# A change to a kernel

A Trainium2 kernel in Tile. Each change is traced through the code before it is run; then its result is given, and at the end why.

## The inputs

From the reference program:

~~~python
kernel_name = 'mk_adj_preln_d4_adj_128_24b017'
~~~

The reference program's inputs, by name, type and shape:

~~~text
x: float32 [2708, 128]
adj: float32 [2708, 2708]
L0_gnn_W1: float32 [128, 128]
L0_gnn_b1: float32 [128]
L0_gnn_W2: float32 [128, 128]
L0_gnn_b2: float32 [128]
L1_gnn_W: float32 [128, 128]
L1_gnn_a: float32 [1, 256]
L2_gnn_W_self: float32 [128, 128]
L2_gnn_W_neigh: float32 [128, 128]
L3_gnn_kernel: float32 [128, 128]
L3_gnn_bias: float32 [128]
~~~

## The kernel

This version passes the check below. Parts that the changes do not touch are left out, as marked.

~~~python
from contextlib import ExitStack
import concourse.bass as bass
import concourse.tile as tile
from concourse import mybir
from concourse.masks import make_identity
from concourse._compat import with_exitstack
F32 = mybir.dt.float32
U32 = mybir.dt.uint32
BF16 = mybir.dt.bfloat16
AF = mybir.ActivationFunctionType
ALU = mybir.AluOpType
AX = mybir.AxisListType
PSUM = bass.MemoryType.PSUM
DRAM = bass.MemoryType.DRAM
P = 128
TOPK = 4
PER = P - 3
BIG = float(2**23)
# ... lines 19 to 35 left out
):
    nc = tc.nc
    N, D = x.shape
    assert D == P
    T = -(-N // P)
    TAIL = N - (T - 1) * P
    KBS = [(k0, min(512, N - k0)) for k0 in range(0, N, 512)]
    NKB = len(KBS)
    GROUPS = [(t, min(t + 4, T)) for t in range(0, T, 4)]
    L0_RES = 5
    TAIL_RES = 6
    def width(t):
        return TAIL if t == T - 1 else P
    def cols(t):
        return slice(t * P, t * P + width(t))
    consts = ctx.enter_context(tc.tile_pool(name="consts", bufs=1))
    keep = ctx.enter_context(tc.tile_pool(name="keep", bufs=1))
    small = ctx.enter_context(tc.tile_pool(name="small", bufs=2))
    lay = ctx.enter_context(tc.tile_pool(name="lay", bufs=1))
    big_open = ExitStack()
    big = big_open.enter_context(tc.tile_pool(name="big", bufs=4))
    dram = ctx.enter_context(tc.tile_pool(name="dram", bufs=1, space=DRAM))
    ps_s = ctx.enter_context(tc.tile_pool(name="ps_s", bufs=2, space=PSUM))
    ps_a = ctx.enter_context(tc.tile_pool(name="ps_a", bufs=1, space=PSUM))
    def pin(ins):
        return tc.keep_in_program_order(ins)
# ... lines 62 to 67 left out
    resident = {}
# ... lines 69 to 73 left out
            c = resident[i] = pools["res"].tile([P, N + 1], F32, name=f"res{i}")
# ... lines 75 to 103 left out
    xs = keep.tile([P, T, D], F32, name="xs")
# ... lines 105 to 118 left out
    def give(i, b):
        box, k = places.pop((i, b))
        (free if box is held else free_late).append((box, k))
    def load_columns(c):
        t0, t1 = COLS[c]
        b, o = t0 // 4, P * (t0 % 4)
        w = min(t1 * P, N) - t0 * P
        runs = []
        for i in range(t0, T - 1):
            if (i, b) not in places:
                places[i, b] = take(i, b)
            box, k = places[i, b]
# ... lines 131 to 134 left out
        for box, k, tiles in runs:
# ... lines 136 to 143 left out
    def load_uppers(c):
        t0, t1 = COLS[c]
        e = t1 * P
        for i in range(t0, min(t1, T - 1)):
# ... lines 148 to 154 left out
            if i == LAST_ROWS:
                uppers["last"] = big.tile([P, N + 1], F32, name="upper", tag="big")
# ... lines 157 to 162 left out
    for t0, t1 in ((0, 4), (4, 12), (12, T - 1)):
# ... lines 164 to 169 left out
    ident = consts.tile([P, P], F32, name="ident")
# ... lines 171 to 177 left out
    def load_w(name, w):
        t = consts.tile([P, P], F32, name=name)
        nc.gpsimd.dma_start(t, w)
        return t
    def load_b(name, b):
        t = consts.tile([P, P], F32, name=name)
# ... lines 184 to 190 left out
    a_nat = consts.tile([P, 2], F32, name="a_nat")
    with nc.allow_non_contiguous_dma(reason="256 elements"):
        nc.gpsimd.dma_start(
            a_nat, bass.AP(tensor=l1_a.tensor, offset=l1_a.offset, ap=[[1, P], [P, 2]])
        )
    ident_b = consts.tile([P, P], BF16, name="ident_b")
    nc.vector.tensor_copy(ident_b, ident)
# ... lines 198 to 214 stand in the diff
    nc.vector.memset(at_place[:, :3], -1.0)
    nc.vector.memset(at_place[:, DUP], -1.0)
    nc.vector.memset(at_place[:, P + 2 :], float(PER))
    at_tile = consts.tile([P, T], F32, name="at_tile")
    nc.gpsimd.iota(at_tile, [[1, T]], base=0, channel_multiplier=0, allow_small_or_imprecise_dtypes=True)
    own_id = consts.tile([P, T], F32, name="own_id")
    nc.gpsimd.iota(own_id, [[0, T]], base=0, channel_multiplier=1, allow_small_or_imprecise_dtypes=True)
    vals = consts.tile([P, 5, T], BF16, name="vals")
    nc.vector.tensor_copy(vals[:, 0, :], own_id)
    nc.vector.tensor_copy(vals[:, 1, :], at_tile)
    empty = consts.tile([P, 5, T], BF16, name="empty")
    nc.vector.memset(empty, 0.0)
    for v, first, fill in ((1, 3, float(P // 2)), (2, 2, -1e5)):
        nc.gpsimd.affine_select(
            out=empty[:, v, :], in_=empty[:, v, :], pattern=[[0, T]],
            compare_op=ALU.is_ge, fill=fill, base=-first, channel_multiplier=1,
        )
        nc.gpsimd.affine_select(
            out=empty[:, v, :], in_=empty[:, v, :], pattern=[[-PER, T]],
            compare_op=ALU.is_ge, fill=fill, base=N + 2, channel_multiplier=-1,
# ... lines 235 to 254 left out
    def acc(b):
        return ps_a.tile([P, 512], F32, name=f"acc{b}")
    def warm(p, n):
        for _ in range(n):
# ... lines 259 to 263 left out
    def span(g):
        return slice(GROUPS[g][0] * P, min(GROUPS[g][1] * P, N))
    def layernorm_relu(dst, g):
        t0, t1 = GROUPS[g]
        n = t1 - t0
        st = small.tile([P, 4, 6], F32, name="ln_st")
        mv = small.tile([P, 4, 2], F32, name="ln_mv")
        rs = small.tile([P, 4], F32, name="ln_rs")
# ... lines 272 to 276 left out
        nm = small.tile([P, 4], F32, name="ln_nm")
# ... lines 278 to 280 left out
        for t in range(t0, t1):
            o = t - t0
            nc.scalar.activation(
# ... lines 284 to 286 left out
                scale=rs[:, o : o + 1],
# ... lines 288 to 303 left out
    def transposed(dst, src, g, copy=evacuate):
        t0, t1 = GROUPS[g]
        p = ps_s.tile([P, 512], F32, name="ps")
        for t in range(t0, t1):
            o = (t - t0) * P
            nc.tensor.transpose(
                p[:, o : o + width(t)], src[: width(t), t, :], ident[: width(t), : width(t)]
            )
        copy(dst[:, span(g)], p[:, : span(g).stop - span(g).start])
    def node_product(srcT, w, g, use, behind=False):
        t0, t1 = GROUPS[g]
        p = ps_s.tile([P, 4, P], F32, name="ps")
# ... lines 316 to 326 left out
    def aggregate(y, done, more=None, kept=0, back=1, first=1):
        out = [acc(b) for b in range(NKB)]
        last = T - pools["n"]
# ... lines 330 to 364 left out
    NG = len(GROUPS)
# ... lines 366 to 374 left out
    def normed0(g):
        t0, t1 = GROUPS[g]
        n = t1 - t0
        st = small.tile([P, 4, 6], F32, name="ln_st")
        mv = small.tile([P, 4, 2], F32, name="ln_mv")
        rs = small.tile([P, 4], F32, name="ln_rs")
        nm = small.tile([P, 4], F32, name="ln_nm")
# ... lines 382 to 387 left out
    def relu0(g):
        t0, t1 = GROUPS[g]
        n = t1 - t0
        mv, rs, nm = scales0[g]
# ... lines 392 to 404 left out
        t0, t1 = GROUPS[g]
# ... lines 406 to 413 left out
        t0, t1 = GROUPS[g]
        for x_, (dst, w) in enumerate(((y1, w1), (hw2, w2))):
# ... lines 416 to 429 left out
    totals = lay.tile([P, N], F32, name="totals", tag="U")
# ... lines 431 to 436 left out
            sums[c] = ps_s.tile([P, 512], F32, name="ps")
# ... lines 438 to 451 left out
        t0, t1 = COLS[c]
        p = ps_s.tile([P, 512], F32, name="ps")
# ... lines 454 to 478 left out
        t0, t1 = COLS[c]
# ... lines 480 to 491 left out
        t0, t1 = COLS[c]
# ... lines 493 to 499 left out
    def product(i, b, last=False):
        if not s1:
            s1.extend(acc(x_) for x_ in range(NKB))
        k0, n = KBS[b]
# ... lines 504 to 521 left out
        for x_, (lhs, rhs, o) in enumerate(parts_):
# ... lines 523 to 550 left out
        free_late.extend((more, k) for k in range(5))
    AHEAD = {0: 2, 1: 2, 2: 3, 3: 4, 4: 4}
    for c in range(len(COLS) - 2):
        t0, t1 = COLS[c]
# ... lines 555 to 565 left out
        for x_, (i, b) in enumerate(steps):
# ... lines 567 to 587 left out
    for x_, (i, b) in enumerate(steps):
# ... lines 589 to 607 left out
        t0, t1 = GROUPS[g]
        p = ps_s.tile([P, 4, P], F32, name="ps")
# ... lines 610 to 619 left out
        t0, t1 = GROUPS[g]
        p = ps_s.tile([P, 512], F32, name="ps")
# ... lines 622 to 641 left out
        t0, t1 = GROUPS[g]
# ... lines 643 to 656 left out
    for x_ in range(NKB + 3):
# ... lines 658 to 668 left out
    res = l0.enter_context(tc.tile_pool(name="l0_res", bufs=1))
    pools.update(res=res_rows, n=L0_RES)
# ... lines 671 to 675 left out
    LATE = T - 5
    strips = []
    nc.vector.memset(top_v[:, T - 1, :], 0.0)
    def strip(t):
# ... lines 680 to 682 left out
        if t > LATE:
            return lay.tile([P, N], F32, name=f"strip{t}", tag="UZ"[t - LATE - 1])
# ... lines 685 to 715 left out
    near_u = res.tile([P, T, TOPK], U32, name="near_u")
# ... lines 717 to 721 left out
        nc.vector.scalar_tensor_tensor(u, u, float(T), q, op0=ALU.mult, op1=ALU.add)
# ... lines 723 to 731 left out
    pin(nc.vector.tensor_scalar(sim, sim, 0.0, None, op0=ALU.max))
    nc.scalar.activation(sim, sim, AF.Ln, bias=d2_eps)
    nc.scalar.activation(sim, sim, AF.Exp, scale=0.5)
    nc.scalar.activation(sim, sim, AF.Exp, scale=-0.5)
# ... lines 736 to 742 left out
    nc.scalar.activation(dinv2, deg2s, AF.Exp, scale=-0.5)
# ... lines 744 to 747 left out
        resident[i] = chunk(i)
    for t0, t1 in ((0, 9), (9, 17), (17, T)):
# ... lines 750 to 767 left out
    rep = consts.tile([P, P], F32, name="rep")
    wrow = consts.tile([P, P], F32, name="wrow")
    p = ps_s.tile([P, 512], F32, name="ps")
    pin(nc.tensor.transpose(p[:, :P], wg, ident))
    nc.vector.tensor_copy(wgT, p[:, :P])
    p = ps_s.tile([P, 512], F32, name="ps")
# ... lines 774 to 782 left out
    simd = res.tile([P, T, TOPK], F32, name="simd")
    nc.vector.tensor_tensor(
        simd, sim, dinv2[:, :, None].to_broadcast([P, T, TOPK]), ALU.mult
    )
    near_p = res.tile([P, 1], U32, name="near_p")
    simd_p = res.tile([P, 1], F32, name="simd_p")
    nc.vector.memset(near_p, 0)
    nc.vector.memset(simd_p, 0.0)
    for k in range(TOPK):
        for dst, src in ((near_p, near_u), (simd_p, simd)):
            nc.scalar.dma_start(dst[32 * k : 32 * k + TAIL, :], src[:TAIL, T - 1, k : k + 1])
    four_w = res.tile([P, 32], F32, name="four_w")
    nc.vector.tensor_tensor(four_w, ident[:, 0:32], ident[:, 32:64], ALU.add)
    nc.vector.tensor_tensor(four_w, four_w, ident[:, 64:96], ALU.add)
    nc.vector.tensor_tensor(four_w, four_w, ident[:, 96:128], ALU.add)
    def gathered(idx):
        g = res.tile([P, D], F32, name="gath", bufs=23)
        nc.gpsimd.indirect_dma_start(
            out=g[: idx.shape[0], :],
            out_offset=None,
            in_=ydr[:, :],
# ... lines 804 to 815 stand in the diff
            engine.scalar_tensor_tensor(
                xs[:, t, :],
                g,
                simd[:, t, k : k + 1],
                xs[:, t, :],
                op0=ALU.mult,
                op1=ALU.add,
            )
            engine = nc.vector if engine is nc.vector else dve
    def vec(name, n=T, dt=F32):
        return keep.tile([P, n], dt, name=name)
    u2T = lay.tile([P, N], F32, name="u2T", tag="U")
    h1 = lay.tile([P, T, D], F32, name="h1", tag="H")
    hT = lay.tile([P, N], F32, name="h1T", tag="T")
    row_all = lay.tile([P, N], F32, name="row_all", tag="Z")
    r_nat, c_nat = vec("r_nat"), vec("c_nat")
    nc.vector.memset(r_nat[:, T - 1 :], -1e30)
    nc.vector.memset(c_nat[:, T - 1 :], -1e30)
    def add_l0(t, p):
        w = width(t)
        nc.vector.scalar_tensor_tensor(
            xs[:w, t, :], p, dinv2[:w, t : t + 1], xs[:w, t, :], op0=ALU.mult, op1=ALU.add
        )
    def to_x1(g, s2):
# ... lines 840 to 846 stand in the diff
        k0, n = KBS[g]
        if not r_ps:
            r_ps.append(acc(0))
        transposed(hT, h1, g, nc.scalar.copy)
        p = ps_s.tile([P, 512], F32, name="ps")
        nc.tensor.matmul(p[:, :n], rep, hT[:, k0 : k0 + n], start=True, stop=True)
        nc.scalar.copy(row_all[:, k0 : k0 + n], p[:, :n])
        for t in range(t0, t1):
            nc.tensor.transpose(
# ... lines 856 to 890 stand in the diff
            c_ps.append(acc(1))
        for t in range(*GROUPS[g]):
            pin(
                nc.tensor.matmul(
# ... lines 895 to 911 stand in the diff
        if g >= NG - 2:
            complete.append(s2[g])
            return
        to_x1(g, s2)
        layernorm_relu(h1, g)
        for t in late[g]:
# ... lines 918 to 929 stand in the diff
        act.copy(u2T[:, k0 : k0 + n], s2[:, :n])
    for g in (E4, E5):
        p = ps_s.tile([P, 4, P], F32, name="ps")
        for t in range(*GROUPS[g]):
            pe.transpose(p[: width(t), t - GROUPS[g][0], :], u2T[:, cols(t)], ident)
        turned.append(p)
    def x1(g):
        for t in range(*GROUPS[g]):
            w = width(t)
            dve.scalar_tensor_tensor(
                xs[:w, t, :],
                turned[g - E4][:w, t - GROUPS[g][0], :],
                dinv2[:w, t : t + 1],
                xs[:w, t, :],
                op0=ALU.mult,
                op1=ALU.add,
            )
    stats = {
        g: tuple(
            small.tile([P, 4, *n], F32, name="ln_" + name)
            for name, n in (("st", (6,)), ("mv", (2,)), ("rs", ()), ("nm", ()))
# ... lines 951 to 1013 stand in the diff
    spare = l1.enter_context(tc.tile_pool(name="l1_spare", bufs=1))
    row_turn = [0]
    def rowtile(name):
        i = row_turn[0]
# ... lines 1018 to 1156 stand in the diff
    todo = here + [t for t in range(T) if t not in resident]
    assert len(here) == 4 + L0_RES
    def total_chunk(t, n):
        if t in resident:
            return resident.pop(t)
        if n < 2 or n > 10:
            tag = "YU"[n % 2]
            c = lay.tile([P, N], F32, name="chunk" + tag, tag=tag)
        elif n < 6:
            c = big.tile([P, N + 1], F32, name="chunk", tag="big")
        else:
            c = rowtile("chunk")
        w = width(t)
        pin(nc.sync.dma_start(c[:w, :N], adjT[t * P : t * P + w, :]))
        return c
    def total(x_):
        t = todo[x_]
        w = width(t)
        c = early.pop(t, None) or total_chunk(t, x_ - len(here))
        for half in range(2):
# ... lines 1177 to 1183 stand in the diff
                    start=(x_ == 0),
# ... lines 1185 to 1231 stand in the diff
    def signs_of(t):
        w = width(t)
        pin(
            nc.scalar.activation(
                sg[:w, :],
                row_all[:w, :],
                AF.Sign,
                bias=c_nat[:w, t : t + 1],
                accum_out=signs[:w, t : t + 1],
            )
        )
    src_u, rs = vec("src_u", dt=U32), vec("rs")
    ids = vec("ids")
    dve.tensor_copy(ids, sp[:, :T])
    dve.scalar_tensor_tensor(
        src_u, sp[:, T : 2 * T], float(P), ids, op0=ALU.mult, op1=ALU.add
    )
    dve.tensor_copy(rs, sp[:, 4 * T : 5 * T])
    dve.tensor_tensor(rs, sp[:, 3 * T : 4 * T], rs, ALU.add)
# ... lines 1251 to 1256 stand in the diff
            pin(
                nc.gpsimd.indirect_dma_start(
                    out=m[:, c],
                    out_offset=None,
                    in_=adjT[:, :],
                    in_offset=bass.IndirectOffsetOnAxis(ap=src_u[:, t : t + 1], axis=0),
                    element_offset=c.start,
                    bounds_check=N - 1,
                    oob_is_err=False,
                )
# ... lines 1267 to 1276 stand in the diff
    nc.scalar.activation(pw, rs, AF.Exp)
    nc.scalar.activation(nw, rs, AF.Exp, scale=0.01)
    nc.vector.tensor_scalar(kn, rs, cmx, None, op0=ALU.max)
    nc.scalar.activation(kn, kn, AF.Exp, scale=-0.99)
    for v, c in ((pw, 0), (nw, 1)):
# ... lines 1282 to 1284 left out
        dve.tensor_scalar(v[:, :1], v[:, :1], source[:, c : c + 1], None, op0=ALU.mult)
    wt = lay.tile([P, T, P], F32, name="wt", tag="U")
    nc.vector.tensor_copy(wt[:, :, 0], pw)
    nc.vector.tensor_copy(wt[:, :, 1], nw)
    below = spare.tile([P, 4, P], F32, name="below", tag="below")
# ... lines 1290 to 1298 stand in the diff
                p[:, o : o + P], kn[:, t : t + 1].to_broadcast([P, P]), ident, start=True, stop=True
            )
        for t in range(t0, t1):
            o = (t - t0) * P
            act.activation(
                wt[:, t, 2:],
                p[:, o + 2 : o + P],
                AF.Relu,
# ... lines 1307 to 1313 stand in the diff
        p = ps_s.tile([P, 4, P], F32, name="ps")
        for t in range(t0, t1):
            pe.matmul(p[: width(t), t - t0, :], hT[:, cols(t)], wg, start=True, stop=True)
        for a_, e_, n in ((t0, min(t1, T - 1), P), (max(t0, T - 1), t1, TAIL)):
            if a_ < e_:
                dve.tensor_copy(xw[:n, a_:e_, :], p[:n, a_ - t0 : e_ - t0, :])
    at_row = keep.tile([T, PER], F32, name="at_row")
    pe.transpose(sp[:T, 2 * P : 3 * P], kn, ident)
    act.copy(at_row, sp[:T, 2 * P + 2 : 2 * P + 2 + PER])
    pin(nc.sync.dma_start(knot_at.rearrange("(t f) c -> t (f c)", f=PER), at_row))
    signs_of(0)
    q, ahead_of = vec("q"), vec("ahead_of")
    pair_u, knot_u = vec("pair_u", dt=U32), vec("knot_u", dt=U32)
    around = keep.tile([P, T, 2], F32, name="around")
    dve.memset(around, 1.0)
    def row_places(t0, t1):
        q_, a_ = q[:, t0:t1], ahead_of[:, t0:t1]
        dve.tensor_scalar(q_, signs[:, t0:t1], 0.5, N / 2 - 0.25, op0=ALU.mult, op1=ALU.add)
        dve.tensor_scalar(q_, q_, BIG, None, op0=ALU.add)
        dve.tensor_scalar(q_, q_, -BIG, None, op0=ALU.add)
        dve.tensor_copy(knot_u[:, t0:t1], q_)
        dve.tensor_scalar(a_, q_, PER // 2 + 1.0, 1.0 / PER, op0=ALU.add, op1=ALU.mult)
        dve.tensor_scalar(a_, a_, BIG, None, op0=ALU.add)
        dve.tensor_scalar(a_, a_, -BIG, None, op0=ALU.add)
        dve.scalar_tensor_tensor(q_, a_, 3.0, q_, op0=ALU.mult, op1=ALU.add)
        dve.tensor_scalar(pair_u[:, t0:t1], q_, -1.0, None, op0=ALU.add)
    def knots_around(t):
        w = width(t)
        pin(
# ... lines 1343 to 1345 left out
                in_=knot_at[:, :],
                in_offset=bass.IndirectOffsetOnAxis(ap=knot_u[:w, t : t + 1], axis=0),
            )
        )
    def make_knots(t):
# ... lines 1351 to 1370 stand in the diff
                dve.tensor_copy(moving[t + 1][:2, k0 : k0 + n], o[:2, k0 : k0 + n])
        n = P if t < T - 1 else LAST
        for c in (slice(0, HALF), slice(HALF, N)) if t in (0, T - 2, T - 1) else (slice(0, N),):
            pin(nc.sync.dma_start(table[t * P : t * P + n, c], o[:n, c]))
    BATCHES = {5: (0, 8), 12: (8, 16), 18: (16, T)}
    unsigned = list(range(1, T))
    near = []
    for t in range(T):
        if t + 3 < T:
            fetch(t + 3)
        for _ in range(min(len(near), 3)):
            knots_around(near.pop(0))
        make_knots(t)
        for _ in range(2 if t in (3, 7) else 1):
            if unsigned:
                signs_of(unsigned.pop(0))
        if t in BATCHES:
            row_places(*BATCHES[t])
            near.extend(range(*BATCHES[t]))
        if t % 4 == 0 and t // 4 + 1 < NG:
# ... lines 1391 to 1395 left out
    act.activation(inv_s, hb, AF.Exp, scale=2.0, bias=forty)
# ... lines 1397 to 1407 left out
    dve.tensor_scalar(row_all, row_all, rmax, 0.99, op0=ALU.subtract, op1=ALU.mult)
    act.activation(row_all, row_all, AF.Exp, bias=forty)
# ... lines 1410 to 1412 left out
    big = ctx.enter_context(tc.tile_pool(name="big", bufs=5))
# ... lines 1414 to 1417 left out
    py = [acc(b) for b in range(NKB)]
# ... lines 1419 to 1463 left out
        for b, (k0, n) in enumerate(KBS):
# ... lines 1465 to 1473 left out
    for x_, t in enumerate(ORDER):
# ... lines 1475 to 1485 left out
        resident[i] = chunk(i)
# ... lines 1487 to 1490 left out
    pools.update(res=tl.enter_context(tc.tile_pool(name="t_res", bufs=1)))
    yT = lay.tile([P, N], F32, name="yT", tag="U")
    attended = lay.tile([P, T, D], F32, name="attended", tag="Y")
    for b, (k0, n) in enumerate(KBS):
# ... lines 1495 to 1518 left out
        k0, n = KBS[g]
# ... lines 1520 to 1527 left out
    def own(i):
# ... lines 1529 to 1540 left out
        k0, n = KBS[g]
# ... lines 1542 to 1564 left out
        k0, n = KBS[g]
# ... lines 1566 to 1606 left out
~~~

## The check

Each version is built for the chip and then run in the instruction-level simulator with its race detector on. The run must end, and the outputs must be finite and agree with the reference within bounds. A version can fail by a data race, a semaphore race, a deadlock, NaN or inf, wrong values, a read of memory that it has not written, or a refusal by the build. The simulator fills memory that was never written with NaN and refuses most reads of bytes that still belong to an earlier tile. Tile gives a tile its slot at its first write; tiles of one tag take their slots in the order in which the code first writes them, while other ready work may be reordered; a deadlock over slots is found when the kernel is built. The race detector takes semaphore waits and drains, with what follows from them, as order. Queue order serves between TensorE's matmuls and transposes, except in the row-tile case below; on another engine it does not order a compute instruction's write after an earlier compute instruction's read, whatever the distance. It also counts as data races, when nothing orders them, two engines on one PSUM bank and 32-partition quadrant, reads included; two matmuls from different row tiles of one tiling mode into one bank and quadrant; and two Pool instructions in which different Q7 cores both read or both write the same 16 partitions, the cores being counted from each operand's start partition. A wait on an engine's compute instruction covers its earlier compute instructions. Most reads of SBUF or PSUM bytes last written under another tensor's name are refused, padding included.

## Change 1, to the kernel above

~~~diff
--- before.py
+++ after.py
@@ -198,17 +198,14 @@
     ones_b = consts.tile([P, P], BF16, name="ones_b")
     nc.vector.memset(ones_b, 1.0)
     behind = consts.tile([P, T], F32, name="behind")
-    nc.gpsimd.iota(behind[:, : T - 1], [[-P, T - 1]], base=N - P + 1, channel_multiplier=0, allow_small_or_imprecise_dtypes=True)
-    nc.vector.memset(behind[:, T - 1 :], 1.0)
+    nc.gpsimd.iota(behind, [[-P, T]], base=N, channel_multiplier=-1, allow_small_or_imprecise_dtypes=True)
     forty = consts.tile([P, 1], F32, name="forty")
     nc.vector.memset(forty, 40.0)
-    tri = consts.tile([P, P], BF16, name="tri")
+    above = consts.tile([P, P], BF16, name="above")
     nc.gpsimd.affine_select(
-        out=tri, in_=ones_b, pattern=[[-1, P]], compare_op=ALU.is_ge, fill=0.0, base=0, channel_multiplier=1
+        out=above, in_=ones_b, pattern=[[1, P]], compare_op=ALU.is_ge, fill=0.0, base=-1, channel_multiplier=-1
     )
     pick = ident[:, 0:2]
-    minus_b = consts.tile([P, 32], BF16, name="minus_b")
-    nc.vector.memset(minus_b, -1.0)
     DUP = slice(P, P + 3)
     at_place = consts.tile([P, P + 3], F32, name="at_place")
     nc.gpsimd.iota(at_place[:, :P], [[1, P]], base=-2, channel_multiplier=0, allow_small_or_imprecise_dtypes=True)
@@ -804,12 +801,6 @@
             in_offset=bass.IndirectOffsetOnAxis(ap=idx, axis=0),
         )
         return g
-    def last_near():
-        g = gathered(near_p)
-        dve.tensor_scalar(four_w, four_w, simd_p, None, op0=ALU.mult)
-        p = ps_s.tile([P, 512], F32, name="ps")
-        pe.matmul(p[:TAIL, :P], four_w[:, :TAIL], g, start=True, stop=True)
-        return p
     def add_near(t, engine=nc.vector):
         for k in range(TOPK):
             g = gathered(near_u[:, t, k : k + 1])
@@ -840,7 +831,6 @@
         k0, n = KBS[g]
         nc.scalar.copy(u2T[:, k0 : k0 + n], s2[g][:, :n])
         node_product(u2T, None, g, add_l0)
-    own = keep.tile([P, T, P], BF16, name="own", tag="own")
     r_ps = []
     def terms(g):
         t0, t1 = GROUPS[g]
@@ -856,35 +846,6 @@
                 r_ps[0][: width(t), t : t + 1], row_all[:1, cols(t)], ident[:1, :1]
             )
         nc.vector.tensor_copy(r_nat[:, t0:t1], r_ps[0][:, t0:t1])
-    def row_sums(g):
-        t0, t1 = GROUPS[g]
-        prod = res.tile([P, 4, D], F32, name="prod")
-        dve.tensor_tensor(
-            prod[:, : t1 - t0, :],
-            h1[:, t0:t1, :],
-            wrow[:, None, :].to_broadcast([P, t1 - t0, D]),
-            ALU.mult,
-        )
-        return prod
-    def natural(g, prod):
-        t0, t1 = GROUPS[g]
-        e = min(t1, T - 1)
-        dve.tensor_reduce(r_nat[:, t0:e], prod[:, : e - t0, :], AX.X, ALU.add)
-        if e < t1:
-            dve.tensor_reduce(
-                r_nat[:TAIL, e:t1], prod[:TAIL, e - t0 : t1 - t0, :], AX.X, ALU.add
-            )
-    def as_row(g):
-        t0, t1 = GROUPS[g]
-        k0, n = KBS[g]
-        p = ps_s.tile([P, 512], F32, name="ps")
-        for t in range(t0, t1):
-            w = width(t)
-            o = (t - t0) * P
-            pe.transpose(
-                p[:, o : o + w], r_nat[:w, t : t + 1].to_broadcast([w, P]), ident[:w, :w]
-            )
-        return act.copy(row_all[:, k0 : k0 + n], p[:, :n])
     c_ps = []
     def column_terms(g):
         if not c_ps:
@@ -895,17 +856,6 @@
                     c_ps[0][: width(t), t : t + 1], hT[:, cols(t)], wga[:, 0:1], start=True, stop=True
                 )
             )
-    def own_tiles(g):
-        t0, t1 = GROUPS[g]
-        for c0, c1, w in ((t0, min(t1, T - 1), P), (max(t0, T - 1), t1, TAIL)):
-            n = c1 - c0
-            if n <= 0:
-                continue
-            rows_ = row_all[:w, c0 * P : c0 * P + n * w].rearrange("p (t f) -> p t f", f=w)
-            mine = r_nat[:w, c0:c1, None].to_broadcast([w, n, w])
-            o = own[:w, c0:c1, :w]
-            pin(nc.vector.tensor_tensor(o, rows_, mine, ALU.is_equal))
-            nc.vector.tensor_tensor(o, o, tri[:w, None, :w].to_broadcast([w, n, w]), ALU.mult)
     late = {0: (15,), 1: (16,), 2: (17,), 3: (18,)}
     complete = []
     def done_l0(g, s2):
@@ -918,12 +868,21 @@
             add_near(t, dve)
         if g:
             terms(g - 1)
-        if g == 2:
-            own_tiles(0)
     for t in range(15):
         add_near(t)
     aggregate(y2, done_l0, lambda i: spread(y2, nc.sync) if i == 4 else None, kept=4, back=5)
     E4, E5 = NG - 2, NG - 1
+    near_late = {
+        t: [gathered(near_u[:, t, k : k + 1]) for k in range(TOPK)] for t in (T - 3, T - 2)
+    }
+    last_four = gathered(near_p)
+    for t, gs in near_late.items():
+        for k, g in enumerate(gs):
+            pin(
+                nc.gpsimd.scalar_tensor_tensor(
+                    xs[:, t, :], g, simd[:, t, k : k + 1], xs[:, t, :], op0=ALU.mult, op1=ALU.add
+                )
+            )
     turned = []
     for g, s2 in zip((E4, E5), complete):
         k0, n = KBS[g]
@@ -951,63 +910,133 @@
         )
         for g in (E4, E5)
     }
-    def moments(t):
-        st, mv, _, _ = stats[t // 4]
-        dve.bn_stats(st[:, t % 4, :], xs[:, t, :])
-        dve.bn_aggr(mv[:, t % 4, :], st[:, t % 4, :])
+    def moments(*tiles):
+        for t in tiles:
+            dve.bn_stats(stats[t // 4][0][:, t % 4, :], xs[:, t, :])
+        for t in tiles:
+            dve.bn_aggr(stats[t // 4][1][:, t % 4, :], stats[t // 4][0][:, t % 4, :])
     def roots(g):
         _, mv, rs, _ = stats[g]
         n = GROUPS[g][1] - GROUPS[g][0]
         act.activation(rs[:, :n], mv[:, :n, 1], AF.Sqrt, bias=ln_eps)
-    def normed(g):
+    def scales(g):
         _, mv, rs, nm = stats[g]
-        t0, t1 = GROUPS[g]
-        n = t1 - t0
+        n = GROUPS[g][1] - GROUPS[g][0]
         dve.reciprocal(rs[:, :n], rs[:, :n])
         dve.scalar_tensor_tensor(
             nm[:, :n], mv[:, :n, 0], -1.0, rs[:, :n], op0=ALU.mult, op1=ALU.mult
         )
-        for o in range(n):
-            last = nc.scalar.activation(
-                h1[:, t0 + o, :],
-                xs[:, t0 + o, :],
+    def normed(*tiles):
+        for t in tiles:
+            _, _, rs, nm = stats[t // 4]
+            o = t % 4
+            act.activation(
+                h1[:, t, :],
+                xs[:, t, :],
                 AF.Relu,
                 scale=rs[:, o : o + 1],
                 bias=nm[:, o : o + 1],
             )
-            pin(last)
-        return last
+    def natural(*tiles):
+        for t in tiles:
+            w = width(t)
+            prod = res.tile([P, D], F32, name="prod", bufs=2)
+            dve.scalar_tensor_tensor(
+                prod[:w, :],
+                h1[:w, t, :],
+                1.0,
+                wrow[:w, :],
+                op0=ALU.mult,
+                op1=ALU.mult,
+                accum_out=r_nat[:w, t : t + 1],
+            )
+    def rows_of(g):
+        t0, t1 = GROUPS[g]
+        p = ps_s.tile([P, 512], F32, name="ps")
+        for t in range(t0, t1):
+            w = width(t)
+            o = (t - t0) * P
+            pe.transpose(
+                p[:, o : o + w], r_nat[:w, t : t + 1].to_broadcast([w, P]), ident[:w, :w]
+            )
+        return p
+    def as_row(g, p):
+        k0, n = KBS[g]
+        return act.copy(row_all[:, k0 : k0 + n], p[:, :n])
+    def turned_h(g, p):
+        t0, t1 = GROUPS[g]
+        for t in range(t0, t1):
+            o = (t - t0) * P
+            pe.transpose(
+                p[:, o : o + width(t)], h1[: width(t), t, :], ident[: width(t), : width(t)]
+            )
+    def copy_h(g, p):
+        act.copy(hT[:, span(g)], p[:, : span(g).stop - span(g).start])
     later = vec("later")
+    mask0 = keep.tile([P, N], BF16, name="mask0", tag="own")
     rank, tile_of, at_of = vec("rank"), vec("tile_of"), vec("at_of")
     nc.gpsimd.memset(later[:, T - 1 :], 0.0)
     nc.gpsimd.memset(rank[:, T - 1 :], 0.0)
+    sp = acc(4)
+    LIST = 5 * T
+    pe.matmul(
+        sp[:, :LIST], ident_b, empty.rearrange("p v t -> p (v t)"), start=True, stop=False
+    )
     column_terms(0)
-    add_near(T - 3, dve)
+    column_terms(1)
+    E3 = E4 - 1
+    q0, n = KBS[E3]
+    e4, e5 = range(*GROUPS[E4]), range(*GROUPS[E5])
     x1(E4)
-    for t in range(*GROUPS[E4]):
-        moments(t)
+    p = acc(2)
+    turned_h(E3, p)
+    copy_h(E3, p)
+    x1(E5)
+    moments(*e4)
     roots(E4)
-    x1(E5)
-    normed(E4)
-    p = last_near()
-    prod = row_sums(E4 - 1)
-    natural(E4 - 1, prod)
-    as_row(E4 - 1)
-    column_terms(1)
-    column_terms(2)
+    dve.tensor_scalar(four_w, four_w, simd_p, None, op0=ALU.mult)
+    p = ps_s.tile([P, 512], F32, name="ps")
+    pe.matmul(p[:TAIL, :P], four_w[:, :TAIL], last_four, start=True, stop=True)
+    moments(T - 2)
+    q = acc(3)
+    pe.matmul(q[:, :n], rep, hT[:, q0 : q0 + n], start=True, stop=True)
     dve.tensor_tensor(xs[:TAIL, T - 1, :], xs[:TAIL, T - 1, :], p[:TAIL, :P], ALU.add)
     moments(T - 1)
-    add_near(T - 2, dve)
-    moments(T - 2)
+    scales(E4)
+    act.copy(row_all[:, q0 : q0 + n], q[:, :n])
+    normed(*e4[:2])
     roots(E5)
-    prod = row_sums(E4)
-    exps_after = normed(E5)
-    with tc.issue_after(exps_after.ins):
+    normed(*e4[2:])
+    column_terms(2)
+    for t in range(*GROUPS[E3]):
+        pe.transpose(r_ps[0][: width(t), t : t + 1], row_all[:1, cols(t)], ident[:1, :1])
+    scales(E5)
+    normed(*e5)
+    dve.scalar_tensor_tensor(
+        mask0[:, :P], row_all[:, :P], r_nat[:, 0:1], above, op0=ALU.is_le, op1=ALU.mult
+    )
+    dve.tensor_scalar(mask0[:, P:q0], row_all[:, P:q0], r_nat[:, 0:1], None, op0=ALU.is_le)
+    dve.tensor_copy(r_nat[:, slice(*GROUPS[E3])], r_ps[0][:, slice(*GROUPS[E3])])
+    natural(*e4)
+    p = rows_of(E4)
+    as_row(E4, p)
+    natural(*e5)
+    p = rows_of(E5)
+    hi = small.tile([P, 1], F32, name="hi_n")
+    dve.tensor_reduce(hi, r_nat, AX.X, ALU.max)
+    placed = as_row(E5, p)
+    with tc.issue_after(placed.ins):
         exps = nc.scalar.preload_act_table_set("natural_log_exp_and_others")
-    natural(E4, prod)
-    as_row(E4)
-    natural(E5, row_sums(E5))
-    as_row(E5)
+    pe.matmul(r_ps[0][:, 256:384], hi.to_broadcast([P, P]), ident, start=True, stop=True)
+    for g, p in ((E4, acc(2)), (E5, acc(3))):
+        turned_h(g, p)
+        copy_h(g, p)
+    rmax, r_n, w_n = vec("rmax", 1), vec("r_n"), vec("w_n")
+    dve.tensor_reduce(rmax, r_ps[0][:, 256:384], AX.X, ALU.max)
+    dve.tensor_scalar(r_n, r_nat, rmax, None, op0=ALU.subtract)
+    dve.tensor_scalar(mask0[:, q0:], row_all[:, q0:], r_nat[:, 0:1], None, op0=ALU.is_le)
+    with tc.issue_after(exps.ins):
+        act.activation(w_n, r_n, AF.Exp, scale=0.01)
     l0.close()
     l1 = ExitStack()
     flags = l1.enter_context(tc.tile_pool(name="l1_flags", bufs=3))
@@ -1018,139 +1047,152 @@
         row_turn[0] = (i + 1) % L0_RES
         return res_rows.tile([P, N + 1], F32, name=name, tag=f"res{T - L0_RES + i}")
     cnt = (acc(2), acc(3))
-    def node_max(name, v, p):
-        hi = small.tile([P, 1], F32, name="hi_n")
-        nc.vector.tensor_reduce(hi, v, AX.X, ALU.max)
-        nc.tensor.matmul(p, hi.to_broadcast([P, P]), ident, start=True, stop=True)
-        top = vec(name, 1)
-        nc.vector.tensor_reduce(top, p, AX.X, ALU.max)
-        return top
-    def first_mask():
-        mk = flags.tile([P, N], BF16, name="mask")
-        dve.tensor_scalar(mk, row_all, r_nat[:, 0:1], None, op0=ALU.is_le)
-        return mk
-    hi = small.tile([P, 1], F32, name="hi_n")
-    dve.tensor_reduce(hi, r_nat, AX.X, ALU.max)
-    pe.matmul(r_ps[0][:, 256:384], hi.to_broadcast([P, P]), ident, start=True, stop=True)
-    mask0 = first_mask()
-    rmax = vec("rmax", 1)
-    dve.tensor_reduce(rmax, r_ps[0][:, 256:384], AX.X, ALU.max)
-    r_n = vec("r_n")
-    dve.tensor_scalar(r_n, r_nat, rmax, None, op0=ALU.subtract)
-    for g in range(E4 - 1, NG):
-        transposed(hT, h1, g, act.copy)
-    w_n = vec("w_n")
-    with tc.issue_after(exps.ins):
-        pin(nc.scalar.activation(w_n, r_n, AF.Exp, scale=0.01))
-    seen = lay.tile([P, N], BF16, name="seen", tag="H")
-    sp = acc(4)
-    LIST = 5 * T
-    nc.tensor.matmul(
-        sp[:, :LIST], ident_b, empty.rearrange("p v t -> p (v t)"), start=True, stop=False
-    )
+    lists = lay.tile([P, 2 * N], BF16, name="lists", tag="H")
+    seen = lists[:, :N]
     tot = [ps_s.tile([P, 512], F32, name="ps") for _ in range(2)]
     QUARTER = N // 4
     SPLIT = QUARTER // 2
     assert N % 4 == 0
-    def place(t):
+    SUMMED_HERE = (2, 6)
+    own_later = {t: vec(f"own_later{t}", 1) for t in SUMMED_HERE}
+    masks = {}
+    def mask(t):
         w = width(t)
         rt = r_nat[:w, t : t + 1]
         a, e = t * P, t * P + w
-        def count(c0, c1, what, mask, start, stop):
-            b = c0 // 512
-            g = 32 * (b % 4)
-            nc.tensor.matmul(
-                cnt[b // 4][g : g + 32, c0 - 512 * b : c1 - 512 * b],
-                what[:w, :32],
-                mask,
-                start=start,
-                stop=stop,
-            )
-        mk = mask0 if t == 0 else flags.tile([P, N], BF16, name="mask")
-        if t in (2, 6):
-            nc.vector.tensor_scalar(mk[:w, a:e], row_all[:w, a:e], rt, None, op0=ALU.is_le)
-            nc.vector.tensor_scalar(
+        if t == 0:
+            masks[t] = mask0
+            return
+        mk = masks[t] = flags.tile([P, N], BF16, name="mask")
+        here_ = t in SUMMED_HERE
+        dve.scalar_tensor_tensor(
+            mk[:w, a:e],
+            row_all[:w, a:e],
+            rt,
+            above[:w, :w],
+            op0=ALU.is_le,
+            op1=ALU.mult,
+            **(dict(accum_out=own_later[t][:w]) if here_ else {}),
+        )
+        if e < N:
+            dve.tensor_scalar(
                 mk[:w, e:],
                 row_all[:w, e:],
                 rt,
-                0.0,
+                0.0 if here_ else None,
                 op0=ALU.is_le,
-                op1=ALU.add,
-                accum_out=later[:w, t : t + 1],
-            )
-        else:
-            if t:
-                covered = nc.vector.tensor_scalar(mk[:w, a:], row_all[:w, a:], rt, None, op0=ALU.is_le)
-            if t == 1:
-                pin(covered)
-            if e < N:
-                summed = nc.scalar.activation(
-                    seen[:w, e:], mk[:w, e:], AF.Copy, accum_out=later[:w, t : t + 1]
-                )
-                if t == 0:
-                    pin(summed)
+                **(dict(op1=ALU.add, accum_out=later[:w, t : t + 1]) if here_ else {}),
+            )
+    def summed(t):
+        w, a = width(t), t * P
+        if t not in SUMMED_HERE:
+            act.activation(
+                seen[:w, a:], masks[t][:w, a:], AF.Copy, accum_out=later[:w, t : t + 1]
+            )
+    def counts(t):
+        w, a = width(t), t * P
+        mk = masks.pop(t)
         for b, (k0, n) in enumerate(KBS):
             c0, c1 = max(a, k0), k0 + n
-            if c0 < c1:
-                count(c0, c1, ones_b, mk[:w, c0:c1], t == 0, False)
-        count(a, e, minus_b, own[:w, t, :w], False, e == N or e % 512 == 0)
-    def counted(b):
-        t0, t1 = GROUPS[b]
+            if c0 >= c1:
+                continue
+            g = 32 * (b % 4)
+            pe.matmul(
+                cnt[b // 4][g : g + 32, c0 - k0 : c1 - k0],
+                ones_b[:w, :32],
+                mk[:w, c0:c1],
+                start=(t == 0),
+                stop=(c0 < a + w),
+            )
+    count_rows = {}
+    def count_row(b):
         n = KBS[b][1]
         g = 32 * (b % 4)
-        row = spare.tile([1, 512], F32, name="row")
-        nc.scalar.copy(row[:, :n], cnt[b // 4][g : g + 1, :n])
-        for t in range(t0, t1):
-            o = (t - t0) * P
-            nc.tensor.transpose(
+        row = count_rows[b] = spare.tile([1, 512], F32, name="row")
+        act.copy(row[:, :n], cnt[b // 4][g : g + 1, :n])
+    def count_turn(b):
+        row = count_rows.pop(b)
+        for t in range(*GROUPS[b]):
+            o = (t - GROUPS[b][0]) * P
+            pe.transpose(
                 c_ps[0][: width(t), 32 + t : 33 + t], row[:, o : o + width(t)], ident[:1, :1]
             )
-        nc.vector.tensor_tensor(
+    def ranked(b):
+        t0, t1 = GROUPS[b]
+        for t in range(t0, t1):
+            if t in SUMMED_HERE:
+                dve.tensor_tensor(
+                    later[:, t : t + 1], later[:, t : t + 1], own_later[t], ALU.add
+                )
+        dve.tensor_tensor(
             later[:, t0:t1], later[:, t0:t1], behind[:, t0:t1], ALU.subtract
         )
         for c0, c1, w in ((t0, min(t1, T - 1), P), (max(t0, T - 1), t1, TAIL)):
             if c0 < c1:
-                nc.vector.tensor_tensor(
+                dve.tensor_tensor(
                     rank[:w, c0:c1], c_ps[0][:w, 32 + c0 : 32 + c1], later[:w, c0:c1], ALU.subtract
                 )
+    boxes = {}
+    def box(first, n, made):
+        for i in range(n):
+            boxes[first + i] = made, i
+    def in_spare(first):
+        box(
+            first,
+            8,
+            (
+                spare.tile([P, 8, T], BF16, name="in_tile"),
+                spare.tile([P, 8, P + 3], BF16, name="in_place"),
+                spare.tile([P, 5, 8, T], BF16, name="in_tile_v"),
+            ),
+        )
+    def in_lists(first, n):
+        o = N
+        made = []
+        for shape, size in (("(i t) -> i t", n * T), ("(i t) -> i t", n * (P + 3)), ("(v i t) -> v i t", 5 * n * T)):
+            kw = dict(i=n) if shape[1] == "i" else dict(v=5, i=n)
+            made.append(lists[:, o : o + size].rearrange("p " + shape.replace("-> ", "-> p "), **kw))
+            o += size
+        assert o <= 2 * N
+        box(first, n, made)
     def listed(t0, t1):
         n = t1 - t0
+        (ta, pl, tv), i = boxes[t0]
         r_, a_, m_ = rank[:, t0:t1], tile_of[:, t0:t1], at_of[:, t0:t1]
-        nc.vector.tensor_scalar(a_, r_, -(PER + 1) / 2.0, 1.0 / PER, op0=ALU.add, op1=ALU.mult)
-        nc.vector.tensor_scalar(a_, a_, 1.5 * BIG, None, op0=ALU.add)
-        nc.vector.tensor_scalar(a_, a_, -1.5 * BIG, None, op0=ALU.add)
-        nc.vector.scalar_tensor_tensor(m_, a_, -float(PER), r_, op0=ALU.mult, op1=ALU.add)
-        ta = spare.tile([P, 8, T], BF16, name="in_tile")
-        nc.vector.tensor_tensor(
-            ta[:, :n, :],
+        dve.tensor_scalar(a_, r_, -(PER + 1) / 2.0, 1.0 / PER, op0=ALU.add, op1=ALU.mult)
+        dve.tensor_scalar(a_, a_, 1.5 * BIG, None, op0=ALU.add)
+        dve.tensor_scalar(a_, a_, -1.5 * BIG, None, op0=ALU.add)
+        dve.scalar_tensor_tensor(m_, a_, -float(PER), r_, op0=ALU.mult, op1=ALU.add)
+        dve.tensor_tensor(
+            ta[:, i : i + n, :],
             at_tile[:, None, :].to_broadcast([P, n, T]),
             a_[:, :, None].to_broadcast([P, n, T]),
             ALU.is_equal,
         )
-        pl = spare.tile([P, 8, P + 3], BF16, name="in_place")
-        nc.vector.tensor_tensor(
-            pl[:, :n, :],
+        dve.tensor_tensor(
+            pl[:, i : i + n, :],
             at_place[:, None, :].to_broadcast([P, n, P + 3]),
             m_[:, :, None].to_broadcast([P, n, P + 3]),
             ALU.is_equal,
         )
-        tv = spare.tile([P, 5, 8, T], BF16, name="in_tile_v")
-        nc.vector.tensor_tensor(
-            tv[:, :, :n, :],
-            ta[:, None, :n, :].to_broadcast([P, 5, n, T]),
+        dve.tensor_tensor(
+            tv[:, :, i : i + n, :],
+            ta[:, None, i : i + n, :].to_broadcast([P, 5, n, T]),
             vals[:, :, t0:t1, None].to_broadcast([P, 5, n, T]),
             ALU.mult,
         )
-        for t in range(t0, t1):
-            w, i = width(t), t - t0
-            nc.tensor.matmul(
+    def joined(t0, t1):
+        for t in range(t0, t1):
+            (_, pl, tv), i = boxes.pop(t)
+            w = width(t)
+            pe.matmul(
                 sp[:3, :LIST].rearrange("p (v t) -> p v t", t=T)[:, 2:, 1:],
                 pl[:w, i, DUP],
                 tv[:w, 2:, i, : T - 1],
                 start=False,
                 stop=False,
             )
-            nc.tensor.matmul(
+            pe.matmul(
                 sp[:, :LIST], pl[:w, i, :P], tv[:w, :, i, :], start=False, stop=(t == T - 1)
             )
     here = sorted(resident)
@@ -1177,7 +1219,7 @@
             for g in range(4):
                 k0 = QUARTER * g + SPLIT * half
                 n = (SPLIT, QUARTER - SPLIT)[half]
-                nc.tensor.matmul(
+                pe.matmul(
                     tot[half][32 * g : 32 * g + 32, :n],
                     w_n[:w, t : t + 1].to_broadcast([w, 32]),
                     c[:w, k0 : k0 + n],
@@ -1185,47 +1227,75 @@
                     stop=(x_ == T - 1),
                 )
     early = {todo[len(here) + n]: total_chunk(todo[len(here) + n], n) for n in range(2)}
+    cmx = vec("cmx", 1)
+    s_n, sig, hb, c_n = vec("s_n"), vec("sig"), vec("hb"), vec("c_n")
+    c_hi, cmax = vec("c_hi", 1), vec("cmax", 1)
+    def column_max():
+        dve.tensor_copy(c_nat[:, : T - 1], c_ps[0][:, : T - 1])
+        dve.tensor_copy(c_nat[:TAIL, T - 1 :], c_ps[0][:TAIL, T - 1 : T])
+        dve.tensor_reduce(c_hi, c_nat, AX.X, ALU.max)
+        pe.matmul(
+            c_ps[0][:, 384:512], c_hi.to_broadcast([P, P]), ident, start=True, stop=True
+        )
     def node_terms():
-        for g in range(E4 - 1, NG):
-            column_terms(g)
-        nc.vector.tensor_copy(c_nat[:, : T - 1], c_ps[0][:, : T - 1])
-        nc.vector.tensor_copy(c_nat[:TAIL, T - 1 :], c_ps[0][:TAIL, T - 1 : T])
-        cmax = node_max("cmax", c_nat, c_ps[0][:, 384:512])
-        nc.vector.tensor_scalar(cmx, cmax, rmax, -1.0, op0=ALU.add, op1=ALU.mult)
-        c_n = vec("c_n")
-        nc.vector.tensor_scalar(c_n, c_nat, rmax, None, op0=ALU.add)
-        nc.vector.tensor_scalar(hb, c_n, 0.0, -0.495, op0=ALU.max, op1=ALU.mult)
-        nc.scalar.activation(s_n, c_n, AF.Exp, scale=0.99)
-        nc.scalar.activation(sig, hb, AF.Exp)
-    cmx = vec("cmx", 1)
-    s_n, sig, hb = vec("s_n"), vec("sig"), vec("hb")
+        dve.tensor_reduce(cmax, c_ps[0][:, 384:512], AX.X, ALU.max)
+        dve.tensor_scalar(cmx, cmax, rmax, -1.0, op0=ALU.add, op1=ALU.mult)
+        dve.tensor_scalar(c_n, c_nat, rmax, None, op0=ALU.add)
+        dve.tensor_scalar(hb, c_n, 0.0, -0.495, op0=ALU.max, op1=ALU.mult)
+        act.activation(s_n, c_n, AF.Exp, scale=0.99)
+        act.activation(sig, hb, AF.Exp)
     def split_terms():
         parts_of_r = keep.tile([P, 2, T], F32, name="parts_of_r")
-        nc.vector.tensor_copy(vals[:, 2, :], r_n)
-        nc.vector.tensor_tensor(parts_of_r[:, 0, :], r_n, vals[:, 2, :], ALU.subtract)
-        nc.vector.tensor_copy(vals[:, 3, :], parts_of_r[:, 0, :])
-        nc.vector.tensor_tensor(parts_of_r[:, 1, :], parts_of_r[:, 0, :], vals[:, 3, :], ALU.subtract)
-        nc.vector.tensor_copy(vals[:, 4, :], parts_of_r[:, 1, :])
-    done = 0
-    LISTED = {7: (0, 8), 15: (8, 16), 19: (16, 20), T - 1: (20, T)}
-    TOTALS = {0: 2, 1: 2, **{t: 1 for t in (2, 3, 4, 5, 6, 7, 8, 9, 11, 13, 15, 17, 19)}}
+        dve.tensor_copy(vals[:, 2, :], r_n)
+        dve.tensor_tensor(parts_of_r[:, 0, :], r_n, vals[:, 2, :], ALU.subtract)
+        dve.tensor_copy(vals[:, 3, :], parts_of_r[:, 0, :])
+        dve.tensor_tensor(parts_of_r[:, 1, :], parts_of_r[:, 0, :], vals[:, 3, :], ALU.subtract)
+        dve.tensor_copy(vals[:, 4, :], parts_of_r[:, 1, :])
+    def totals(n):
+        so_far[0] += n
+        for x_ in range(so_far[0] - n, so_far[0]):
+            total(x_)
+    so_far = [0]
+    TOTALS = {0: 2, 10: 2, 11: 0, **{t: 1 for t in (*range(1, 10), 12, 13, 14)}}
     for t in range(T):
-        place(t)
-        if t % 4 == 3 or t == T - 1:
-            counted(t // 4)
-        if t in LISTED:
-            listed(*LISTED[t])
-        if t in (1, 2, 5, 8, 11):
-            own_tiles(1 + (t + 1) // 3)
+        mask(t)
+        if t % 4 == 1 and t >= 5:
+            ranked(t // 4 - 1)
         if t == 1:
             split_terms()
-        for _ in range(TOTALS.get(t, 0)):
-            total(done)
-            done += 1
-    node_terms()
-    for x_ in range(done, T):
-        total(x_)
-    assert not resident
+        if t == 5:
+            column_max()
+        if t == 6:
+            node_terms()
+        if t == 10:
+            in_spare(0)
+            listed(0, 8)
+        if t == 14:
+            in_spare(8)
+            listed(8, 12)
+        summed(t)
+        counts(t)
+        if t % 4 == 3:
+            count_row(t // 4)
+        if t % 4 == 0 and t:
+            count_turn(t // 4 - 1)
+        if t == 11:
+            joined(0, 8)
+        if t == 15:
+            joined(8, 12)
+        if t in (2, 3, 4):
+            column_terms(t + 1)
+        totals(TOTALS.get(t, 0))
+    listed(12, 16)
+    in_lists(16, T - 16)
+    ranked(4)
+    listed(16, 20)
+    count_row(5)
+    count_turn(5)
+    ranked(5)
+    listed(20, T)
+    totals(1)
+    joined(12, T)
     sg = lay.tile([P, N], BF16, name="sg", tag="H")
     signs = vec("signs")
     nc.vector.memset(signs[:, T - 1 :], 0.0)
@@ -1251,6 +1321,7 @@
     dve.tensor_tensor(rs, sp[:, 2 * T : 3 * T], rs, ALU.add)
     moving = {}
     tots = keep.tile([P, QUARTER], F32, name="tots", tag="own")
+    totals(1)
     def fetch(t):
         m = moving[t] = big.tile([P, N + 1], F32, name="mov", tag="big")
         for c in (slice(0, HALF), slice(HALF, N)) if t == 0 else (slice(0, N),):
@@ -1267,10 +1338,6 @@
             )
     for t in range(3):
         fetch(t)
-    for half in range(2):
-        x0 = tots[:, SPLIT * half : (SPLIT, QUARTER)[half]]
-        act.copy(x0, tot[half][:, : x0.shape[1]])
-        dve.scalar_tensor_tensor(x0, x0, 0.0, x0, op0=ALU.is_equal, op1=ALU.add)
     wk = vec("wk")
     nc.vector.scalar_tensor_tensor(wk, degs, 0.0, w_n, op0=ALU.not_equal, op1=ALU.mult)
     pw, nw, kn = vec("pw"), vec("nw"), vec("kn")
@@ -1290,9 +1357,9 @@
     for g in range(4):
         dve.tensor_copy(below[:, g, :], ident[:, 32 * g : 32 * g + 1].to_broadcast([P, P]))
     dve.memset(below[:, :, 0:1], 0.0)
-    def weights(g):
+    def weights(g, p=None):
         t0, t1 = GROUPS[g]
-        p = ps_s.tile([P, 512], F32, name="ps")
+        p = ps_s.tile([P, 512], F32, name="ps") if p is None else p
         for t in range(t0, t1):
             o = (t - t0) * P
             pe.matmul(
@@ -1307,7 +1374,13 @@
                 scale=pw[:, t : t + 1],
                 bias=nw[:, t : t + 1],
             )
-    weights(0)
+    weights(0, acc(5))
+    totals(T - so_far[0])
+    assert not resident
+    for half in range(2):
+        x0 = tots[:, SPLIT * half : (SPLIT, QUARTER)[half]]
+        act.copy(x0, tot[half][:, : x0.shape[1]])
+        dve.scalar_tensor_tensor(x0, x0, 0.0, x0, op0=ALU.is_equal, op1=ALU.add)
     xw = lay.tile([P, T, D], F32, name="xw", tag="Y")
     def weighted(g):
         t0, t1 = GROUPS[g]
@@ -1351,20 +1424,27 @@
         m = moving.pop(t)
         o = rowtile("knots")
         p = [acc(b) for b in range(NKB)]
+        for b, (k0, n) in enumerate(KBS):
+            pe.matmul(p[b][:, :n], wt[:, t, :], m[:, k0 : k0 + n], start=True, stop=(t > 0))
         if t == 0:
+            pieces = []
             for b, (k0, n) in enumerate(KBS):
+                inside = []
                 for g in range(4):
                     a_, e_ = max(k0, QUARTER * g), min(k0 + n, QUARTER * (g + 1))
                     if a_ < e_:
-                        pe.matmul(
-                            p[b][:, a_ - k0 : e_ - k0],
-                            below[:, g, :],
-                            tots[:, a_ - QUARTER * g : e_ - QUARTER * g],
-                            start=(a_ == k0),
-                            stop=False,
-                        )
-        for b, (k0, n) in enumerate(KBS):
-            pe.matmul(p[b][:, :n], wt[:, t, :], m[:, k0 : k0 + n], start=(t > 0), stop=True)
+                        inside.append((a_ - e_, g, b, a_, e_))
+                inside.sort()
+                pieces.extend((x_ > 0, *v) for x_, v in enumerate(inside))
+            for rest_, _, g, b, a_, e_ in sorted(pieces, key=lambda v: v[0]):
+                r = slice(0, P) if rest_ else slice(32 * g, 32 * g + 32)
+                pe.matmul(
+                    p[b][:, a_ - KBS[b][0] : e_ - KBS[b][0]],
+                    below[r, g, :],
+                    tots[r, a_ - QUARTER * g : e_ - QUARTER * g],
+                    start=False,
+                    stop=True,
+                )
         for b, (k0, n) in enumerate(KBS):
             (dve.tensor_copy if b % 2 else act.copy)(o[:, k0 : k0 + n], p[b][:, :n])
             if t < T - 1:
~~~

### Trace

1. The diff, hunk by hunk.
 - `behind` becomes one iota, `tri` becomes `above`, and `minus_b` goes.
 - `last_near`, `own`, `row_sums`, `own_tiles` and the old `natural` and `as_row` go.
 - Near gathers for T-3, T-2 and `near_p` are hoisted, with Pool adds into `xs`.
 - The normalisation of E4 and E5 is respread. It uses acc(2), acc(3), early `sp` = acc(4), and `mask0` on tag "own".
 - `place`/`counted` become `mask`, `summed`, `counts`, `count_row`, `count_turn` and `ranked`, and the old `listed` is split into `listed` and `joined`. `lists` is on tag "H".
 - `node_terms` splits, and the loop schedule over t changes.
 - `tots` is filled later, and `weights(0)` uses acc(5).
 - `make_knots` puts the `wt` matmul first, then row-tile pieces of `below`.

2. What is T? The old code adds near rows for tiles 0 to 14, `late` adds 15 to 18, then T-3, T-2 and T-1. Each tile occurs once only if T-3 = 19, so T = 22. `BATCHES` agrees: by t = 18, 19 + 2 signs are popped, tiles 1 to 21. NG = 6, E3 = 3, E4 = tiles 16..19, E5 = tiles 20 and 21. q0 = 1536.

3. Rank formula. `above` keeps j - p - 1 >= 0, so j > p. Row i sums `r_j <= r_i` over j > i, and column j counts earlier rows with `r_j <= r_i`. The true rank is count + (N-1-i) - later. `behind` = N - 128t - p = N - i gives that plus one. The old N - P + 1 - 128t also gave plus one. Consistent, provided `behind` is subtracted once.

4. Pool adds into `xs`. Gathers total 8 + 1, within `bufs=23`. Each `scalar_tensor_tensor` has SBUF operands at start partition 0, so each core stays on its own partitions. x1(E4) and moments read `xs` later, ordered by Tile. No PSUM operand is on Pool.

5. PSUM slots. The two `turned` tiles hold both "ps" slots; x1(E4) and x1(E5) read them before `p` for the last tile is written. acc(2) serves `turned_h(E3)`, then E4, then `cnt[0]`. acc(3) serves `q`, E5, then `cnt[1]`. Each copy out precedes the next first write. acc(4) was s2[4], copied to `u2T` before the first `sp` matmul. acc(5) was s2[5], also copied. `tot` holds both "ps" slots until the late copies, and `weights(0, acc(5))` avoids them. No cycle appears.

6. Are `row_all` and `r_nat` complete when `mask0` is made? `terms` covers groups 0 to 2, so `:q0` is written. Group 3 comes from `q` and the transposes, groups 4 and 5 from `rows_of`. The last piece `mask0[:, q0:]` follows `as_row(E5)`. Written before read.

7. `lists` holds 2N bf16, 4N bytes, no more than `h1` on tag "H". For n = 6, `in_lists` needs 6*22 + 6*131 + 5*6*22 = 132 + 786 + 660 = 1578 elements, under N. `seen` is the first half, so the halves are disjoint. `in_spare(8)` at t = 14 follows `joined(0, 8)` at t = 11. `sg` waits for the last `joined`.

8. `make_knots(0)`. The `wt` matmul starts each bank over all its columns, so the bits are set. Per bank at most one piece has 32 rows; the rest have 128. Thus no bank gets two different 32-row tiles. `below[:, g, :]` is nonzero only on row 32g, which is inside the slice, so the value is kept.

9. The loop schedule, run by hand.
 - t = 3: `count_row(0)`. t = 4: `count_turn(0)`. t = 5: 5 % 4 = 1, so `ranked(0)`.
 - t = 9: `ranked(1)`; t = 10 lists 0..8. t = 13: `ranked(2)`; t = 14 lists 8..12.
 - t = 17: `ranked(3)`. t = 19: `count_row(4)`. t = 20: `count_turn(4)`.
 - t = 21, the last trip: 21 % 4 = 1 and 21 >= 5, so `ranked(21 // 4 - 1)` = `ranked(4)`.

10. Does the code after the loop repeat group 4? It runs `listed(12, 16)`, `in_lists(16, T - 16)`, then `ranked(4)` again. `ranked` is not idempotent: it writes `later[:, t0:t1] = later[:, t0:t1] - behind[:, t0:t1]` in place. After two calls, `later[:, 16:20]` lacks 2(N - i). The second `rank` is count - later + 2(N - i), too large by N - i. No line resets `later`, and `summed(16..19)` ran before both calls. Since N > 2688, the error is at least 129 and reaches above 640 for tile 16. `listed(16, 20)` reads this second rank.

11. Consequence. `at_of` and `tile_of` place 512 nodes at wrong list positions. Some collide with other nodes, and `sp` sums both ids, tiles and r parts. Vacated places keep the empty default. `src_u` is built from these sums, and a tile sum of 22 or more passes `bounds_check=N - 1`; such rows are skipped with `oob_is_err=False`. Then row m in `mov` keeps the slot's older bytes. If the simulator tracks skipped rows one by one, this would be a refused read; otherwise finite numbers go on. The row weights from `rs` and the knot table are wrong either way.

12. Remaining places. `column_max` at t = 5 follows `column_terms(3..5)` at t = 2, 3, 4. Totals issue 16 + 1 + 1 = 18, then `T - so_far[0]` = 4, so all 22 are summed. `own_later` is added once, in groups 0 and 1 only.

13. Forecast. The repeated `ranked(4)` at t = 21 and after the loop is certain on every schedule, and no ordering fault was found before it. The sorted list is corrupted, so the attention output should differ from the reference. The alternative is a refusal at gathered rows skipped by the bounds check. Finite wrong values are the more likely report.

Verdict before the run: it gives wrong values (chance of passing: 5 in 100).

### Result

The version was refused by the build.

~~~text
ValueError: I-2506: Engine Pool is invalid for TensorScalarPtr instruction. Must be DVE. A scalar_tensor_tensor runs only on the Vector engine (DVE), and the compiler refuses the program. Use nc.vector.scalar_tensor_tensor
  line 1684, in kernel: kernel_body(tc, *args, o)
  line 882, in kernel_body: nc.gpsimd.scalar_tensor_tensor(
~~~

## Why change 1 failed

Another version passed the same check. Against the failing version (the hunks that bear on the fault; 3 others are left out):

~~~diff
--- before.py
+++ after.py
@@ -876,13 +876,18 @@
         t: [gathered(near_u[:, t, k : k + 1]) for k in range(TOPK)] for t in (T - 3, T - 2)
     }
     last_four = gathered(near_p)
-    for t, gs in near_late.items():
-        for k, g in enumerate(gs):
-            pin(
-                nc.gpsimd.scalar_tensor_tensor(
-                    xs[:, t, :], g, simd[:, t, k : k + 1], xs[:, t, :], op0=ALU.mult, op1=ALU.add
-                )
-            )
+    for g, k in zip(near_late[T - 2], range(TOPK)):
+        pin(nc.gpsimd.tensor_scalar(g, g, simd[:, T - 2, k : k + 1], None, op0=ALU.mult))
+        pin(nc.gpsimd.tensor_tensor(xs[:, T - 2, :], g, xs[:, T - 2, :], ALU.add))
+    for g, k in zip(near_late[T - 3], range(TOPK)):
+        dve.scalar_tensor_tensor(
+            xs[:, T - 3, :],
+            g,
+            simd[:, T - 3, k : k + 1],
+            xs[:, T - 3, :],
+            op0=ALU.mult,
+            op1=ALU.add,
+        )
     turned = []
     for g, s2 in zip((E4, E5), complete):
         k0, n = KBS[g]
@@ -1259,7 +1264,7 @@
     TOTALS = {0: 2, 10: 2, 11: 0, **{t: 1 for t in (*range(1, 10), 12, 13, 14)}}
     for t in range(T):
         mask(t)
-        if t % 4 == 1 and t >= 5:
+        if t % 4 == 1 and 5 <= t < T - 1:
             ranked(t // 4 - 1)
         if t == 1:
             split_terms()
~~~

The build stops at `nc.gpsimd.scalar_tensor_tensor(`, in the added loop over `near_late.items()`. It says that Pool is invalid for this instruction and that "A scalar_tensor_tensor runs only on the Vector engine (DVE)". The rule that decides the case comes from that message. No event order, value or slot matters: the first such call, for `t = T - 3` and `k = 0`, is already illegal. The other printed calls of this operation use `nc.vector`, `dve`, or `add_near`'s `engine`, whose printed values are `nc.vector` and `dve`.

The repair removes every Pool use of it. For `T - 2`, each of the four terms becomes `nc.gpsimd.tensor_scalar(g, g, simd[:, T - 2, k : k + 1], ...)` followed by `nc.gpsimd.tensor_tensor(xs[:, T - 2, :], g, ...)`. This is the same multiply and add in two instructions, and the passing build accepts both on Pool. For `T - 3` the fused form stays and moves to `dve`. This cures the fault: the sum into `xs` is still computed, on engines that the build allows.

On a chip. The build refuses this version, so no program exists and nothing reaches a chip.

The trace in hindsight. Step 4 reached the faulty instruction. It checked memory, start partition and cores, and closed with "No PSUM operand is on Pool". It assumed without checking that Pool has the fused operation. The diff showed the risk: the old `add_near(T - 3, dve)` and `add_near(T - 2, dve)` became a call on `nc.gpsimd`, where no other printed `scalar_tensor_tensor` goes.

Steps 9 and 10 correctly found that `ranked(4)` runs twice. The passing version lacks this second fault, since `5 <= t < T - 1` skips the call at t = 21. Its wrong values were not run here, and a build refusal comes before any value.

Step 5 looked for cycles only in PSUM. In the failing code `wt` takes tag "U" before `totals(T - so_far[0])`. There x_ = 20 gives n = 11 and `"YU"[n % 2]` is "U", while `make_knots` finishes reading `wt` only after `tots` is complete. A slot deadlock is likely, not run.

To carry over. When a change moves an operation to another engine, check that this engine has that very operation before checking operands, cores and order; here the build accepted `tensor_scalar` and `tensor_tensor` on Pool but not `scalar_tensor_tensor`.
